# A change to a kernel

A Trainium2 kernel in raw Bass. Each change is traced through the code before it is run; then its result is given, and at the end why.

## The inputs

From the reference program:

~~~python
kernel_name = 'mk_adj_preln_d4_adj_r2_fb45a6'
~~~

The reference program's inputs, by name, type and shape:

~~~text
x: float32 [8, 1024, 128]
adj: int32 [8, 1024, 1024]
L0_gnn_W: float32 [256, 128]
L0_gnn_b: float32 [128]
L1_gnn_W_msg: float32 [128, 128]
L1_gnn_W_upd: float32 [128, 128]
L1_gnn_bias: float32 [128]
L2_gnn_W: float32 [128, 128]
L2_gnn_a: float32 [1, 256]
L3_gnn_W: float32 [128, 128]
L3_gnn_a: float32 [1, 256]
~~~

## The kernel

This version passes the check below. Parts that the changes do not touch are left out, as marked.

~~~python
from contextlib import ExitStack
import numpy as np
import concourse.bass as bass
from concourse import mybir
DT = mybir.dt
ALU = mybir.AluOpType
ACT = mybir.ActivationFunctionType
AX = mybir.AxisListType
B, N, C = 8, 1024, 128
P = 128
T = N // P
S = 25
SLOTS = 22
# ... lines 14 to 18 left out
Q = N // MEM
PAT = 2 ** MEM
CODE = 128
HALF = N // 2
SLOPE = 0.2
# ... lines 24 to 28 left out
def build(nc, x, adj, w0, b0, w1m, w1u, b1, w2, a2, w3, a3, out):
    f32, f16, bf16, i32, u32, fp8 = DT.float32, DT.float16, DT.bfloat16, DT.int32, DT.uint32, DT.float8e5
    V, A_, G = nc.vector, nc.scalar, nc.gpsimd
# ... lines 32 to 34 left out
    table = [nc.dram_tensor(f"h0_table{i}", [ROWS, C], f32, kind="Internal").ap() for i in range(2)]
    ctx = ExitStack()
    with ctx:
        def sb(name, shape, dt=f32):
            return ctx.enter_context(nc.sbuf_tensor(name, shape, dt))
        def ps(name, shape, dt=f32):
            return ctx.enter_context(nc.psum_tensor(name, shape, dt))
        def sem(name):
            return ctx.enter_context(nc.semaphore(name))
        ident = sb("ident", [P, P])
        ident16 = sb("ident16", [P, P], f16)
        mask_pos = sb("mask_pos", [P, P], bf16)
        mask_neg = sb("mask_neg", [P, P], bf16)
        identb = sb("identb", [P, P], bf16)
        group = sb("group", [P, Q], f16)
        weigh = sb("weigh", [P, 32], f16)
        keep = sb("keep", [P, T, K8])
        sel_a = sb("sel_a", [P, P], bf16)
# ... lines 53 to 62 stand in the diff
        adj_t = [sb(f"adj_t{i}", [P, T, N], f16) for i in range(2)]
        mask = [sb(f"mask{i}", [P, T, N], fp8) for i in range(2)]
        x_lead = sb("x_lead", [P, T, C])
        x_s = sb("x_s", [P, T, C])
        subsets = sb("subsets", [P, PAT, C])
        code_s = [sb(f"code_s{i}", [P, Q]) for i in range(2)]
        code = sb("code", [P, Q])
        top = sb("top", [P, T, K8])
        topi = sb("topi", [P, T, K8], i32)
        idx = [sb(f"idx{i}", [P, T, K8], u32) for i in range(2)]
        rows = [sb(f"rows{i}", [P, SLOTS, C]) for i in range(2)]
        pool = sb("pool", [P, T, C])
        one_hot = [sb(f"one_hot{i}", [P, T, HALF], f16) for i in range(2)]
        h0_hi, h0_lo = sb("h0_hi", [P, T, C], f16), sb("h0_lo", [P, T, C], f16)
        picked = sb("picked", [P, N])
        ones16 = sb("ones16", [P, P], f16)
        upper = sb("upper", [P, P], f16)
        h = sb("h", [P, T, C])
        h_t = sb("h_t", [P, N])
        vmat = sb("vmat", [P, T, C + 1])
# ... lines 83 to 88 stand in the diff
            return flat[:, k * N:(k + 1) * N].rearrange("p (t c) -> p t c", t=T)
        setup = in_e(1, 3).rearrange("p t c -> p (t c)")
        w3_s = setup[:, 7 * P:8 * P]
        w2t = in_e(1, 2)[:, 0, :]
        weigh_f = in_e(1, 2)[:, 1, 0:32]
        zrow = in_e(1, 2)[0:1, 2, :]
        part, upper_f, member = (setup[:, k * P:(k + 1) * P] for k in range(3))
        part_i, member_i = (setup[:, k * P:(k + 1) * P].bitcast(i32) for k in (3, 4))
        member, member_i = member[:, 0:32], member_i[:, 0:32]
        group_i = setup[:, 5 * P:5 * P + Q].bitcast(i32)
        h0_d = in_e(0, 0)
        h0_r = in_e(0, 2)
        upto = [in_e(0, j, f16).rearrange("p t c -> p (t c)") for j in range(T)]
        pool_t = in_e(0, 1).rearrange("p t c -> p (t c)")
# ... lines 103 to 117 left out
        rdeg = sb("rdeg", [P, T])
        sd = sb("sd", [P, T, 2])
        bias1, bias2 = sb("bias1", [P, T]), sb("bias2", [P, T])
        split3 = sb("split3", [P, T, 3], bf16)
        split6 = sb("split6", [P, T, 6], bf16)
        left = sb("left", [P, T])
        left2 = sb("left2", [P, T])
        row = sb("row", [P, N], bf16)
        least = sb("least", [P, 1])
        wmax, zmax, peak, ucol, vcol, empty = (sb(n, [P, T]) for n in
                                               ("wmax", "zmax", "peak", "ucol", "vcol", "empty"))
        rsum = sb("rsum", [P, T])
        ps_d = ps("ps_d", [P, N])
# ... lines 131 to 136 stand in the diff
        s_const = sem("s_const")
        s_wt = sem("s_wt")
        s_wc = sem("s_wc")
        s_wsd = sem("s_wsd")
        s_wsc = sem("s_wsc")
        s_zero = sem("s_zero")
        s_xl = sem("s_xl")
        s_xs = sem("s_xs")
        s_adj = sem("s_adj")
        s_lead = [sem(f"s_lead{i}") for i in range(2)]
        s_lt = sem("s_lt")
        s_at = sem("s_at")
        s_code = sem("s_code")
        s_codes = sem("s_codes")
        s_coded = sem("s_coded")
        s_h0d = sem("s_h0d")
        s_h0r = sem("s_h0r")
        s_h0hi = sem("s_h0hi")
        s_h0lo = sem("s_h0lo")
        s_upto = sem("s_upto")
        s_cnt = sem("s_cnt")
        s_rank = sem("s_rank")
        s_hot = sem("s_hot")
        s_pick = sem("s_pick")
        s_picked = sem("s_picked")
        s_gate = sem("s_gate")
        s_h0 = sem("s_h0")
        s_tab = sem("s_tab")
# ... lines 165 to 170 stand in the diff
        s_p0 = sem("s_p0")
        s_x0 = sem("s_x0")
        s_h = sem("s_h")
        s_ht = sem("s_ht")
        s_htc = sem("s_htc")
        s_hm = sem("s_hm")
        s_up = sem("s_up")
        s_hi, s_rest, s_mid, s_lo = sem("s_hi"), sem("s_rest"), sem("s_mid"), sem("s_lo")
        s_upd = sem("s_upd")
        s_msg = sem("s_msg")
# ... lines 181 to 186 stand in the diff
        s_row = sem("s_row")
        s_rb = sem("s_rb")
        s_rel = sem("s_rel")
        s_peak = sem("s_peak")
        s_z = sem("s_z")
        s_e = sem("s_e")
        s_em = sem("s_em")
        s_o = sem("s_o")
        s_oc = sem("s_oc")
        s_neg = sem("s_neg")
        s_exp = sem("s_exp")
        s_mean, s_meanc = sem("s_mean"), sem("s_meanc")
        s_y = sem("s_y")
        s_out = sem("s_out")
        s_chain = sem("s_chain")
        block = ctx.enter_context(nc.Block())
        units = iter(range(2 * RANKS))
        UNITS_AT = {}
        for place, n in PLACES.items():
            UNITS_AT[place] = [u for _, u in zip(range(n), units)]
        def over_graphs(eng, lead0, body, last):
            lead0()
            body(0, 0, None)
            with eng.Fori(0, (B - 2) // 2) as k:
                body(2 * k + 1, 1, 2 * k)
                body(2 * k + 2, 0, 2 * k + 1)
            body(B - 1, 1, B - 2)
            last()
# ... lines 215 to 221 stand in the diff
            for dst, src in ((b0_s, b0), (b1_s, b1)):
                sp.dma_start(dst[:, :], src.rearrange("(a c) -> a c", a=1).broadcast_to([P, C])).then_inc(s_w, 16)
            def lead(b):
                sp.wait_ge(s_h0, 2 * b)
                sp.dma_start(x_lead[:, :, :], x[b].rearrange("(p t) c -> p t c", t=T)).then_inc(s_xl, 16)
            def put_table(b, par, g):
                sp.wait_ge(s_h0, 2 * b + g + 1)
                sp.dma_start(table[par][0:Q * PAT, :].rearrange("(p g r) c -> g p (r c)", g=2, r=PAT)[g],
                             subsets[:, :, :]).then_inc(s_tab, 16)
            def h0_back(dst, par, done):
                single = table[par][0:Q * PAT, :].rearrange("(t a r) c -> r a t c", a=P // MEM, r=PAT)
                for m in range(MEM):
                    sp.dma_start(dst[m:P:MEM], single[PAT // 2 >> m]).then_inc(done, 16)
# ... lines 235 to 240 left out
            def lead0():
                sp.sem_inc(s_out, 16)
# ... lines 243 to 248 left out
            def body(b, par, d):
# ... lines 250 to 252 left out
                if d is not None:
# ... lines 254 to 260 left out
                if d is not None:
# ... lines 262 to 264 left out
                h0_back(h0_d, par, s_h0d)
                if more:
                    put_table(b + 1, 1 - par, 1)
                if d is not None:
                    dense_out(d)
            def last():
                dense_in(B - 1)
                dense_out(B - 1)
            over_graphs(sp, lead0, body, last)
            sp.wait_ge(s_out, 16 * B + 16)
        @block.gpsimd
        def _(gp):
# ... lines 277 to 279 left out
            G.memset(ident[:, :], 0.0).then_inc(s_iota, 1)
            gp.wait_ge(s_iota, 4)
            G.affine_select(out=ident[:, :], in_=ident[:, :], compare_op=ALU.not_equal, fill=1.0, base=0,
# ... lines 283 to 290 left out
            def gate():
                gp.sem_inc(s_gate, 1)
# ... lines 293 to 295 left out
            def gather(b, par, t):
                slot = t % 2
# ... lines 298 to 300 left out
                for r in range(SLOTS):
                    gp.indirect_dma_start(rows[slot][:, r, :], None, table[par],
                                          bass.IndirectOffsetOnAxis(ap=idx[par][:, t, r:r + 1], axis=0))\
                      .then_inc(s_rows[slot], 16)
# ... lines 305 to 307 left out
                    gate()
                load_pair(b, i)
            def body(b, par, d):
                more = not (isinstance(b, int) and b == B - 1)
                if more:
                    pairs(b + 1, 0)
                    pairs(b + 1, 1)
                gp.wait_ge(s_tab, 32 * b + 32)
                gate()
                gp.wait_ge(s_idx, b + 1)
                gate()
                for t in range(T):
# ... lines 320 to 326 stand in the diff
                        gp.dma_start(adj_s[:, :, :], adj_v[b]).then_inc(s_adj, 16)
            def lead0():
                gp.wait_ge(s_zero, 32)
                for i in range(4):
                    pairs(0, i)
            over_graphs(gp, lead0, body, lambda: None)
        @block.scalar
# ... lines 334 to 343 stand in the diff
                    A_.activation(adj_t[par][:, :, k * P:(k + 1) * P],
                                  ps_t[k % 2][:, :].rearrange("p (j n) -> p j n", j=T), ACT.Copy).then_inc(s_at, 1)
                if k > 0:
                    act.wait_ge(s_code, T * b + k)
                    if k > 2:
                        act.sem_inc(s_gate, 1)
                        act.wait_ge(s_coded, T * b + k - 2)
                    A_.activation(code_s[(k - 1) % 2][:, :], ps_t[(k - 1) % 2][:, :].bitcast(f32)[:, Q:2 * Q],
                                  ACT.Copy).then_inc(s_codes, 1)
            def first_part(b, par):
                act.wait_ge(s_h0r, 64 * b + 64)
                A_.activation(h0_hi[:, :, :], h0_r, ACT.Copy, scale=SCALE).then_inc(s_h0hi, 1)
            def masks(b, par):
                act.wait_ge(s_at, T * b + T)
                act.sem_inc(s_gate, 1)
                for m in range(T):
                    A_.activation(mask[par][:, m, :], adj_t[par][:, m, :], ACT.Copy, scale=FP8_BIG, bias=-FP8_BIG,
                                  saturate=False, accum_out=degsum[par][:, m:m + 1]).then_inc(s_mask, 1)
            def ranks(b, par):
                for j in range(T):
                    act.wait_ge(s_upto, (T - 1) * b + min(j + 1, T - 1))
                    act.wait_ge(s_mask, T * b + j + 1)
                    for half in range(2):
                        act.wait_ge(s_cnt, 2 * T * b + 2 * j + half + 1)
                        A_.activation(adj_t[par][:, j, half * HALF:(half + 1) * HALF], ps_a[:, half, :],
                                      ACT.Copy).then_inc(s_rank, 1)
            def relu_t(d, layer):
                act.wait_ge(s_ht, 3 * d + layer)
                A_.activation(h_t[:, :], ps_d[:, :], ACT.Relu).then_inc(s_htc, 1)
            def rows_of(n, value):
                act.wait_ge(s_spt, value)
# ... lines 375 to 382 stand in the diff
                zbase = 48 * d + (0 if one else 16)
                ebase = 48 * d + (0 if one else 16)
                tile = 32 * d + (0 if one else 16) + u
                slot = u % 2
                k1, k2 = (-1.0, -SLOPE) if one else (1.0, 1.0)
                act.wait_ge(s_z, zbase + (u + 1 if one else 2 * u + 1))
                A_.activation(e_s[half][:, m, :], ps_z[:, slot if one else 0, :], ACT.Exp, scale=k1,
# ... lines 390 to 398 stand in the diff
                    q = half * (T // 2) + n
                    act.wait_ge(s_o, 16 * d + (layer - 2) * 8 + q + 1)
                    A_.activation(att[:, q, :], ps_d[:, (q % 2) * HALF:(q % 2) * HALF + C + 1], ACT.Copy)\
                      .then_inc(s_oc, 1)
            def attention(d, layer, b, par):
                for m in range(T):
                    exps(d, layer, 0, m)
                    if m in (1, 5) and b is not None and layer == 2:
                        lead_tile(b, par, 3 + m // 4)
                for m in range(T):
                    exps(d, layer, 1, m)
                    if m in (1, 5) and b is not None and layer == 2:
                        lead_tile(b, par, 5 + m // 4)
                    if m % 2 == 1:
                        n = m // 2
                        act.wait_ge(s_o, 16 * d + (layer - 2) * 8 + n + 1)
                        A_.activation(att[:, n, :], ps_d[:, (n % 2) * HALF:(n % 2) * HALF + C + 1], ACT.Copy)\
# ... lines 416 to 423 stand in the diff
                    lead_tile(b, par, 0)
                    lead_tile(b, par, 1)
                relu_t(d, 1)
                act.wait_ge(s_hm, d + 1)
                A_.activation(hi[:, :, :], ps_z[:, :, :], ACT.Copy).then_inc(s_hi, 1)
                act.wait_ge(s_rest, d + 1)
                A_.activation(mid[:, :, :], rest[:, :, :], ACT.Copy).then_inc(s_mid, 1)
                if b is not None:
                    lead_tile(b, par, 2)
                if g is not None:
                    masks(g, gpar)
                    ranks(g, gpar)
# ... lines 436 to 439 left out
                if b is not None:
                    lead_tile(b, par, 7)
                act.wait_ge(s_neg, d + 1)
                A_.activation(upd[:, :, :], upd[:, :, :], ACT.Exp).then_inc(s_exp, 1)
# ... lines 444 to 446 left out
                if b is not None:
                    lead_tile(b, par, 8)
                rows_of(6, 3 * d + 3)
                attention(d, 3, b, par)
                act.wait_ge(s_mean, d + 1)
                A_.activation(mean_s, ps_d[:, 0:C], ACT.Copy).then_inc(s_meanc, 1)
            def body(b, par, d):
                more = not (isinstance(b, int) and b == B - 1)
                if d is not None:
                    dense(d, b + 1 if more else None, 1 - par, b, par)
                else:
                    first_part(b, par)
                    masks(b, par)
# ... lines 460 to 465 stand in the diff
            over_graphs(act, lead0, body, lambda: dense(B - 1, None, None, None, None))
        @block.vector
        def _(dve):
            done = [0]
            def mark(ins):
                ins.then_inc(s_chain, 1)
                done[0] += 1
            def step(ins):
                mark(ins)
                dve.wait_ge(s_chain, done[0])
            def clear():
                dve.wait_ge(s_chain, done[0])
                dve.sem_clear(s_chain)
                done[0] = 0
            dve.wait_ge(s_iota, 8)
            mark(V.memset(zrow, 0.0))
            mark(V.memset(inv_n[:, :], 1.0 / N))
            mark(V.memset(vmat[:, :, C:C + 1], 1.0))
            mark(V.memset(row[:, :], 0.0))
            mark(V.tensor_copy(part[:, :], part_i[:, :]))
            mark(V.tensor_copy(member[:, :], member_i[:, :]))
            mark(V.tensor_copy(upper[:, :], upper_f[:, :]))
            mark(V.memset(ones16[:, :], 1.0))
            mark(V.memset(keep[:, :, 0:1], 0.0))
            mark(V.memset(keep[:, :, 1:K8], 1.0))
            mark(V.tensor_copy(ident16[:, :], ident[:, :]))
            mark(V.tensor_copy(identb[:, :], ident[:, :]))
            mark(V.tensor_scalar(mask_pos[:, :], ident[:, :], MASK_GAIN, None, ALU.mult))
            mark(V.tensor_scalar(mask_neg[:, :], ident[:, :], -MASK_GAIN, None, ALU.mult))
            dve.wait_ge(s_chain, done[0])
            mark(V.tensor_scalar(sel_a[:, :], part[:, :], 3.0, None, ALU.is_lt))
            mark(V.scalar_tensor_tensor(group[:, :], part[:, :].rearrange("p (a n) -> p a n", a=1).broadcast_to([P, 2, P]), 1.0,
                                        group_i, ALU.is_lt, ALU.mult))
            step(V.tensor_scalar(sel_b[:, :], part[:, :], 3.0, None, ALU.is_ge))
# ... lines 500 to 504 left out
            step(V.scalar_tensor_tensor(sel_b[:, :], part[:, :], 6.0, sel_b[:, :], ALU.is_lt, ALU.mult))
            V.memset(left[:, :], 0.0).then_inc(s_const, 1)
            dve.wait_ge(s_w, 16 * 9)
            def norm(src, dst):
                for t in range(T):
                    mark(V.bn_stats(st[:, t, :], src[:, t, :]))
                dve.wait_ge(s_chain, done[0])
                for t in range(T):
                    mark(V.bn_aggr(mv[:, t, :], st[:, t, :]))
                dve.wait_ge(s_chain, done[0])
# ... lines 515 to 520 left out
                for t in range(T - 1):
                    mark(V.tensor_scalar(dst[:, t, :], src[:, t, :], mv[:, t, 0:1], y0[:, t:t + 1],
# ... lines 523 to 529 left out
            def lead_subsets(b, g):
                if g == 1 or not (isinstance(b, int) and b == 0):
                    dve.wait_ge(s_tab, 32 * b + 16 * g)
                    dve.sem_inc(s_gate, 1)
                mark(V.memset(subsets[:, 0, :], 0.0))
                for m in range(MEM):
                    mark(V.tensor_scalar(subsets[:, PAT // 2 >> m, :], x_lead[:, MEM * g + m, :], 0.0, None, ALU.max))
                dve.wait_ge(s_chain, done[0])
                step(V.tensor_tensor(subsets[:, 3, :], subsets[:, 1, :], subsets[:, 2, :], ALU.max))
                step(V.tensor_tensor(subsets[:, 5:8, :], subsets[:, 1:4, :], subsets[:, 4:5, :].broadcast_to([P, 3, C]),
                                     ALU.max))
                V.tensor_tensor(subsets[:, 9:16, :], subsets[:, 1:8, :], subsets[:, 8:9, :].broadcast_to([P, 7, C]),
                                ALU.max).then_inc(s_h0, 1)
            def tops(b, t):
# ... lines 544 to 547 left out
                dve.sem_inc(s_gate, 1)
# ... lines 549 to 552 left out
            def indices(b, par):
                step(V.tensor_copy(topi[:, :, :], top[:, :, :]))
                mark(V.tensor_scalar(subset[:, :, :], topi[:, :, :], PAT - 1, None, ALU.bitwise_and))
                step(V.tensor_scalar(count[:, :, :], topi[:, :, :], 4, 7, ALU.arith_shift_right, ALU.bitwise_and))
                mark(V.tensor_scalar(topi[:, :, :], topi[:, :, :], 3, 0xFFF0, ALU.arith_shift_right, ALU.bitwise_and))
# ... lines 558 to 571 left out
            def rest_of_h0(b):
                dve.wait_ge(s_h0hi, b + 1)
                V.scalar_tensor_tensor(h0_lo[:, :, :], h0_r, SCALE, h0_hi[:, :, :], ALU.mult, ALU.subtract)\
                 .then_inc(s_h0lo, 1)
# ... lines 576 to 583 left out
            def hot(b, par, u):
                rank, half = SLOTS + 1 + u // 2, u % 2
                V.tensor_scalar(one_hot[u % 2][:, :, :], adj_t[par][:, :, half * HALF:(half + 1) * HALF], rank + 0.5,
# ... lines 587 to 591 left out
            def take(b, par, u):
                half = slice(u % 2 * HALF, (u % 2 + 1) * HALF)
                dve.wait_ge(s_pick, 2 * RANKS * b + u + 1)
                if u < 2:
                    V.tensor_copy(picked[:, half], ps_a[:, u % 2, :]).then_inc(s_picked, 1)
                else:
                    V.tensor_tensor(picked[:, half], picked[:, half], ps_a[:, u % 2, :], ALU.max).then_inc(s_picked, 1)
# ... lines 599 to 603 left out
            def layer0_in(d):
                dve.wait_ge(s_pt, d + 1)
                dve.sem_inc(s_gate, 1)
                dve.wait_ge(s_picked, 2 * RANKS * (d + 1))
                V.scalar_tensor_tensor(pool_t, picked[:, :], 1.0 / SCALE, ps_z[:, :, :].rearrange("p a n -> p (a n)"),
                                       ALU.mult, ALU.max).then_inc(s_poolt, 1)
            def layer0(d):
                dve.wait_ge(s_p0, d + 1)
                step(V.tensor_tensor(upd[:, :, :], ps_d[:, :].rearrange("p (t c) -> p t c", t=T),
                                     b0_s[:, None, :].broadcast_to([P, T, C]), ALU.add))
                dve.wait_ge(s_xs, 16 * d + 16)
                mark(V.scalar_tensor_tensor(x_s[:, :, :], upd[:, :, :], 0.0, x_s[:, :, :], ALU.max, ALU.add))
                dve.wait_ge(s_chain, done[0])
            def normed(d, layer):
                norm(x_s, h).then_inc(s_h, 1)
                dve.wait_ge(s_chain, done[0])
            def message_parts(d):
                dve.wait_ge(s_hi, d + 1)
                V.tensor_tensor(rest[:, :, :], ps_z[:, :, :].rearrange("p a (t c) -> p (a t) c", t=T // 2), hi[:, :, :],
# ... lines 623 to 625 left out
            def layer1(d, par):
                dve.wait_ge(s_up, d + 1)
                step(V.tensor_tensor(upd[:, :, :], ps_d[:, :].rearrange("p (t c) -> p t c", t=T),
                                     b1_s[:, None, :].broadcast_to([P, T, C]), ALU.add))
                dve.wait_ge(s_mask, T * d + T)
                step(V.tensor_scalar(rdeg[:, :], degsum[par][:, :], 1.0 / FP8_BIG, float(N), ALU.mult, ALU.add))
                step(V.tensor_scalar(rdeg[:, :], rdeg[:, :], 1.0, None, ALU.max))
                step(V.reciprocal(rdeg[:, :], rdeg[:, :]))
                dve.wait_ge(s_msg, d + 1)
                for t in range(T):
                    mark(V.scalar_tensor_tensor(upd[:, t, :], ps_z[:, t // 4, (t % 4) * C:(t % 4 + 1) * C],
                                                rdeg[:, t:t + 1], upd[:, t, :], ALU.mult, ALU.add))
                dve.wait_ge(s_chain, done[0])
                step(V.scalar_tensor_tensor(x_s[:, :, :], upd[:, :, :], 0.0, x_s[:, :, :], ALU.max, ALU.add))
            def parts(col, dst, at):
                step(V.tensor_copy(dst[:, :, at], col))
                step(V.tensor_tensor(left[:, :], col, dst[:, :, at], ALU.subtract))
# ... lines 643 to 655 stand in the diff
                dve.wait_ge(s_oc, 16 * d + (layer - 1) * 8)
                if layer == 2:
                    step(V.tensor_scalar(left[:, :], att[:, :, C], 0.0, None, ALU.is_equal))
                    step(V.tensor_tensor(rsum[:, :], att[:, :, C], left[:, :], ALU.add))
                else:
                    step(V.tensor_tensor(rsum[:, :], att[:, :, C], empty[:, :], ALU.add))
                step(V.reciprocal(rsum[:, :], rsum[:, :]))
                step(V.tensor_tensor(att[:, :, 0:C], att[:, :, 0:C],
                                     rsum[:, :, None].broadcast_to([P, T, C]), ALU.mult))
            def layer2_logits(d):
                logits(d, 2)
                mark(V.tensor_scalar(bias1[:, :], sd[:, :, 1], -1.0, None, ALU.mult))
                mark(V.tensor_scalar(bias2[:, :], sd[:, :, 1], -SLOPE, None, ALU.mult))
                parts(sd[:, :, 0], split3, 0).then_inc(s_sp, 1)
            def layer2_end(d):
                attended(d, 2)
                V.tensor_scalar(upd[:, :, :], att[:, :, 0:C], 0.0, None, ALU.min).then_inc(s_neg, 1)
                dve.wait_ge(s_exp, d + 1)
                step(V.scalar_tensor_tensor(upd[:, :, :], att[:, :, 0:C], 0.0, upd[:, :, :], ALU.max, ALU.add))
                step(V.scalar_tensor_tensor(x_s[:, :, :], upd[:, :, :], -1.0, x_s[:, :, :], ALU.add, ALU.add))
            def layer3_peaks(d):
                logits(d, 3)
                mark(V.tensor_copy(bias1[:, :], sd[:, :, 1]))
                mark(V.tensor_scalar(bias2[:, :], sd[:, :, 1], SLOPE, None, ALU.mult))
                parts(sd[:, :, 1], split3, 0).then_inc(s_sp, 1)
                dve.wait_ge(s_rb, d + 1)
                step(V.tensor_reduce(least[:, :], ps_d[:, :], AX.X, ALU.min))
                step(V.tensor_scalar(rel, ps_d[:, :], least[:, 0:1], 1.0, ALU.subtract, ALU.add))
                dve.wait_ge(s_adj, 16 * d + 16)
                for t in range(T):
                    mark(V.tensor_tensor_reduce(out=e_s[t // 4][:, 2 * (t % 4):2 * (t % 4) + 2, :], in0=adj_s[:, t, :],
                                                in1=rel, scale=1.0, scalar=0.0, op0=ALU.mult,
                                                op1=ALU.max, accum_out=wmax[:, t:t + 1]))
                dve.wait_ge(s_chain, done[0])
                mark(V.tensor_scalar(empty[:, :], wmax[:, :], 0.5, None, ALU.is_lt))
                step(V.tensor_scalar(zmax[:, :], wmax[:, :], -1.0, least[:, 0:1], ALU.add, ALU.add))
                step(V.tensor_tensor(zmax[:, :], zmax[:, :], sd[:, :, 0], ALU.add))
                step(V.scalar_tensor_tensor(peak[:, :], zmax[:, :], SLOPE, zmax[:, :], ALU.mult, ALU.max))
                mark(V.tensor_tensor(ucol[:, :], sd[:, :, 0], peak[:, :], ALU.subtract))
                V.scalar_tensor_tensor(vcol[:, :], sd[:, :, 0], SLOPE, peak[:, :], ALU.mult, ALU.subtract).then_inc(s_peak, 1)
                dve.wait_ge(s_peak, d + 1)
                dve.wait_ge(s_chain, done[0])
                step(parts(ucol[:, :], split6, 0))
                parts(vcol[:, :], split6, 3).then_inc(s_sp, 1)
            def layer3_end(d):
                attended(d, 3)
                step(V.tensor_tensor(x_s[:, :, :], att[:, :, 0:C], x_s[:, :, :], ALU.add))
                dve.wait_ge(s_meanc, d + 1)
                for t in range(T):
                    i = V.scalar_tensor_tensor(x_s[:, t, :], mean_s, empty[:, t:t + 1], x_s[:, t, :],
                                               ALU.mult, ALU.add)
                    if t < T - 1:
                        mark(i)
                    else:
                        i.then_inc(s_y, 1)
                dve.wait_ge(s_chain, done[0])
            def body(b, par, d):
# ... lines 713 to 734 left out
                if d is None:
                    rest_of_h0(b)
# ... lines 737 to 739 left out
                        take(b, par, u)
                    lead_norm(nxt)
                    for t in range(T):
                        tops(nxt, t)
                        if t >= 2:
                            pooled(b, t - 2)
                    indices(nxt, 1 - par)
                    lead_subsets(nxt, 0)
                    lead_subsets(nxt, 1)
                    pooled(b, T - 2)
                else:
                    layer0_in(d)
# ... lines 752 to 764 stand in the diff
                    normed(d, 2)
                    pooled(b, 1)
                    layer2_logits(d)
                    combine(d, 2, beside2)
                    pooled(b, 3)
                    layer2_end(d)
                    normed(d, 3)
                    if more:
                        tops(nxt, 6)
                    takes(b, par, "norm3")
                    pooled(b, 4)
                    layer3_peaks(d)
# ... lines 777 to 797 left out
                layer1(d, 1)
                normed(d, 2)
                layer2_logits(d)
                combine(d, 2, lambda u: None)
                layer2_end(d)
                normed(d, 3)
                layer3_peaks(d)
                combine(d, 3, lambda u: None)
                layer3_end(d)
            over_graphs(dve, lead0, body, finish)
        @block.tensor
        def _(pe):
# ... lines 810 to 816 stand in the diff
            mm(ps_d[:, 2:4], w3_s, a3_s[:, :], start=True, stop=True).then_inc(s_wsd, 1)
            pe.wait_ge(s_wsc, 2)
            def transposes(src, dst):
                for t in range(T):
                    last = nc.tensor.transpose(dst(t), src[:, t, :], ident[:, :])
# ... lines 822 to 827 stand in the diff
                if k < T:
                    if k % 2 == 0:
                        i = k // 2
                        pe.wait_ge(s_lead[i % 2], 32 * b + 16 * (i // 2) + 16)
                    if not (isinstance(b, int) and T * b + k < 2):
                        pe.wait_ge(s_coded, T * b + k - 1)
                    for j in range(T):
                        last = nc.tensor.transpose(ps_t[k % 2][:, j * P:(j + 1) * P],
                                                   adj_l[:, k % 4, j * P:(j + 1) * P], ident16[:, :])
                    last.then_inc(s_lt, 1)
                if k > 0:
                    n = k - 1
                    codes = ps_t[n % 2][:, :].bitcast(f32)
                    pe.wait_ge(s_at, T * b + n + 1)
                    for j in range(T):
                        at = adj_t[par][:, j, n * P:(n + 1) * P]
                        mm(codes[:, 32 * j:32 * j + 32], at, weigh[:, :], start=True, stop=True)
                    for j in range(T):
                        at = adj_t[par][:, j, n * P:(n + 1) * P]
                        mm(codes[:, Q + 32 * j:Q + 32 * j + 32], at, weigh[:, :], start=True, stop=False)
                        last = mm(codes[:, Q + 32 * j:Q + 32 * j + 32], ones16[:, :], group[:, 32 * j:32 * j + 32],
                                  start=False, stop=True)
                    last.then_inc(s_code, 1)
            def count(b, par):
                if not (isinstance(b, int) and b == 0):
                    pe.wait_ge(s_picked, 2 * RANKS * b)
                for j in range(T):
                    if j > 0:
                        pe.wait_ge(s_upto, (T - 1) * b + j)
                    for half in range(2):
                        at = slice(half * HALF, (half + 1) * HALF)
                        if j > 0:
                            pe.wait_ge(s_rank, 2 * T * b + 2 * (j - 1) + half + 1)
                        last = mm(ps_a[:, half, :], upper[:, :], adj_t[par][:, j, at], start=True, stop=(j == 0))
                        if j > 0:
                            last = mm(ps_a[:, half, :], ones16[:, :], upto[j][:, at], start=False, stop=True)
                        last.then_inc(s_cnt, 1)
            def pick(b, u, quarters=range(4)):
                for q in quarters:
                    if q == 0:
                        pe.wait_ge(s_hot, 2 * RANKS * b + u + 1)
                        if not (isinstance(b, int) and b == 0 and u < 2):
                            pe.wait_ge(s_picked, 2 * RANKS * b + u - 1)
                    for j in (2 * q, 2 * q + 1):
                        for k, part_k in enumerate((h0_hi, h0_lo)):
                            last = mm(ps_a[:, u % 2, :], part_k[:, j, :], one_hot[u % 2][:, j, :],
                                      start=(j == 0 and k == 0), stop=(j == T - 1 and k == 1))
                    if q == 3:
                        last.then_inc(s_pick, 1)
# ... lines 877 to 892 stand in the diff
                transposes(h, to_d).then_inc(s_ht, 1)
                pe.wait_ge(s_htc, 3 * d + layer)
            def project(dst, w):
                for t in range(T):
                    last = mm(dst(t), h_t[:, t * P:(t + 1) * P], w, start=True, stop=True)
                return last
            def layer1_in(d):
                h_transposes(d, 1)
                project(to_z, w1m_s[:, :]).then_inc(s_hm, 1)
                project(to_d, w1u_s[:, :]).then_inc(s_up, 1)
            def layer1(d):
                pe.wait_ge(s_adj, 16 * d + 16)
                pe.wait_ge(s_lo, d + 1)
                for j in range(T):
                    for i in range(T):
                        for k, part_k in enumerate((hi, mid, lo)):
# ... lines 909 to 919 stand in the diff
                    last = nc.tensor.transpose(ps_zb[0:n, t * P:(t + 1) * P], split[:, t, 0:n], identb[:, :])
                last.then_inc(s_spt, 1)
                pe.wait_ge(s_row, value)
            def unit(par, slot, gain, sel, row, half, m):
                at = slice(half * HALF, (half + 1) * HALF)
                mm(ps_z[:, slot, :], sel[:, :], row[:, at], start=True, stop=False)
                mm(ps_z[:, slot, :], gain[:, :], mask[par][:, m, at], start=False, stop=True).then_inc(s_z, 1)
            def sums(d, layer, half, n):
                q = half * (T // 2) + n
                if n == 0:
                    pe.wait_ge(s_em, 32 * d + (layer - 2) * 16 + (half + 1) * T)
                o = 16 * d + (layer - 2) * 8 + q
                if q >= 2:
                    pe.wait_ge(s_oc, o - 1)
                for m in range(T):
                    last = mm(ps_d[:, (q % 2) * HALF:(q % 2) * HALF + C + 1], e_s[half][:, m, n * P:(n + 1) * P],
# ... lines 936 to 944 stand in the diff
                    unit(par, u % 2, mask_neg, sel_a, row, u // T, u % T)
                    if b is not None and u % 4 == 1:
                        lead_tile(b, par, 3 + u // 4)
                    if u >= T + 1 and u % 2 == 1:
                        sums(d, 2, 0, (u - T) // 2)
# ... lines 950 to 958 stand in the diff
                last.then_inc(s_rb, 1)
                if b is not None:
                    lead_tile(b, par, T)
                if g is not None:
                    picks(g, "peaks")
                part_rows(3 * d + 3, split6, 6)
                for u in range(2 * T):
                    e = 64 * d + 32 + 2 * u
                    if u >= 1:
                        pe.wait_ge(s_e, e - 1)
                    unit(par, 0, mask_pos, sel_a, row, u // T, u % T)
                    if u >= 1:
                        pe.wait_ge(s_e, e)
                    unit(par, 1, mask_pos, sel_b, row, u // T, u % T)
                    if g is not None and u >= 2 and (u - 2) // 4 < len(UNITS_AT["layer3"]):
# ... lines 974 to 979 left out
                for m in range(T):
                    last = mm(ps_d[:, 0:C], inv_n[:, :], vmat[:, m, 0:C], start=(m == 0), stop=(m == T - 1))
                last.then_inc(s_mean, 1)
            def dense(d, par, b, g):
                layer0(d, par)
                if b is not None:
# ... lines 986 to 988 left out
                if b is not None:
                    lead_tile(b, par, 2)
                layer1(d)
                if g is not None:
                    count(g, 1 - par)
                layer2(d, par, b)
                if b is not None:
                    lead_tile(b, par, 7)
                if g is not None:
                    picks(g, "norm3")
                layer3(d, par, b, g)
            def body(b, par, d):
                more = not (isinstance(b, int) and b == B - 1)
                if d is not None:
                    dense(d, 1 - par, b + 1 if more else None, b)
                else:
                    count(b, par)
                    for u in range(2 * RANKS):
# ... lines 1007 to 1012 stand in the diff
            over_graphs(pe, lead0, body, lambda: dense(B - 1, 1, None, None))
_INS = ["x", "adj", "L0_gnn_W", "L0_gnn_b", "L1_gnn_W_msg", "L1_gnn_W_upd", "L1_gnn_bias", "L2_gnn_W",
        "L2_gnn_a", "L3_gnn_W", "L3_gnn_a"]
def kernel(**inputs):
    import concourse.bacc as bacc
    from concourse.bass_utils import run_bass_kernel_spmd
    nc = bacc.Bacc("TRN2", target_bir_lowering=False, num_devices=1)
    arrays, args = {}, []
    for name in _INS:
        a = np.ascontiguousarray(inputs[name])
        arrays[f"in_{name}"] = a
        args.append(nc.dram_tensor(f"in_{name}", a.shape, DT.from_np(a.dtype), kind="ExternalInput").ap())
    args.append(nc.dram_tensor("out_x", (B, N, C), DT.float32, kind="ExternalOutput").ap())
# ... lines 1026 to 1028 left out
~~~

## The check

Each version is built for the chip and then run in the instruction-level simulator with its race detector on. The run must end, and the outputs must be finite and agree with the reference within bounds. A version can fail by a data race, a semaphore race, a deadlock, NaN or inf, wrong values, a read of memory that it has not written, or a refusal by the build. The simulator fills memory that was never written with NaN and refuses most reads of bytes that still belong to an earlier tile. The race detector takes semaphore waits and drains, with what follows from them, as order. Queue order serves between TensorE's matmuls and transposes, except in the row-tile case below; on another engine it does not order a compute instruction's write after an earlier compute instruction's read, whatever the distance. It also counts as data races, when nothing orders them, two engines on one PSUM bank and 32-partition quadrant, reads included; two matmuls from different row tiles of one tiling mode into one bank and quadrant; and two Pool instructions in which different Q7 cores both read or both write the same 16 partitions, the cores being counted from each operand's start partition. A wait on an engine's compute instruction covers its earlier compute instructions. Most reads of SBUF or PSUM bytes last written under another tensor's name are refused, padding included.

## Change 1, to the kernel above

~~~diff
--- before.py
+++ after.py
@@ -53,10 +53,10 @@
         sel_b = sb("sel_b", [P, P], bf16)
         inv_n = sb("inv_n", [P, P])
         w0_s = sb("w0_s", [P, 2, C])
-        w1m_s, w1u_s, w2_s = (sb(n, [P, C]) for n in ("w1m_s", "w1u_s", "w2_s"))
-        w3t = sb("w3t", [P, C])
+        w1m_s, w1u_s = (sb(n, [P, C]) for n in ("w1m_s", "w1u_s"))
+        w2_s, w3t = sb("w2_s", [P, C + 2]), sb("w3t", [P, C + 2])
         a2_s, a3_s = sb("a2_s", [P, 2]), sb("a3_s", [P, 2])
-        w2sd, w3sd = sb("w2sd", [P, 2]), sb("w3sd", [P, 2])
+        w2sd, w3sd = w2_s[:, C:C + 2], w3t[:, C:C + 2]
         b0_s, b1_s = sb("b0_s", [P, C]), sb("b1_s", [P, C])
         adj_s = sb("adj_s", [P, T, N], f16)
         adj_l = sb("adj_l", [P, 4, N], f16)
@@ -83,6 +83,7 @@
         att = sb("att", [P, T, C + 1])
         e_s = [sb(f"e_s{i}", [P, T, HALF]) for i in range(2)]
         e_two = sb("e_two", [P, 2, HALF])
+        e_two4 = [e_two[:, 0, :], e_two[:, 1, :], h_t[:, 0:HALF], h_t[:, HALF:N]]
         rel = e_two[:, :, :].rearrange("p a n -> p (a n)")
         def in_e(i, k, dt=f32):
             flat = e_s[i][:, :, :].rearrange("p t n -> p (t n)").bitcast(dt)
@@ -131,6 +132,8 @@
         ps_z = ps("ps_z", [P, 2, HALF])
         ps_a = ps("ps_a", [P, 2, HALF])
         ps_t = [ps(f"ps_t{i}", [P, N], f16) for i in range(2)]
+        pv_d = ps_d[:, :].rearrange("p (a n) -> p a n", a=2)[:, :, 0:2 * (C + 2)].rearrange("p a (k c) -> p a k c", k=2)
+        pv_z = ps_z[:, :, 0:2 * (C + 2)].rearrange("p a (k c) -> p a k c", k=2)
         ps_zb = ps_z[0:6, 1, :].bitcast(bf16)
         s_w = sem("s_w")
         s_iota = sem("s_iota")
@@ -165,6 +168,7 @@
         s_idx = sem("s_idx")
         s_rows = [sem(f"s_rows{i}") for i in range(2)]
         s_pool = sem("s_pool")
+        s_h0p = sem("s_h0p")
         s_pt = sem("s_pt")
         s_h0t = sem("s_h0t")
         s_poolt = sem("s_poolt")
@@ -181,6 +185,7 @@
         s_x1 = sem("s_x1")
         s_mask = sem("s_mask")
         s_pv = sem("s_pv")
+        s_sd = sem("s_sd")
         s_vm = sem("s_vm")
         s_sp = sem("s_sp")
         s_spt = sem("s_spt")
@@ -215,7 +220,7 @@
         @block.sync
         def _(sp):
             for dst, src in ((w0_s[:, :, :], w0.rearrange("(k p) c -> p k c", p=P)), (w1m_s[:, :], w1m),
-                             (w1u_s[:, :], w1u), (w2_s[:, :], w2), (w3_s, w3)):
+                             (w1u_s[:, :], w1u), (w2_s[:, 0:C], w2), (w3_s, w3)):
                 sp.dma_start(dst, src).then_inc(s_w, 16)
             for dst, src in ((a2_s, a2), (a3_s, a3)):
                 sp.dma_start(dst[:, :], src.rearrange("a (k c) -> (a c) k", k=2), allow_slow_non_contiguous=True).then_inc(s_w, 16)
@@ -320,7 +325,7 @@
                     gather(b, par, t)
                     if more and t in (2, 3):
                         pairs(b + 1, t)
-                    if t == 5:
+                    if t == 6:
                         if d is not None:
                             gp.wait_ge(s_peak, d + 1)
                             gate()
@@ -334,10 +339,10 @@
         def _(act):
             act.wait_ge(s_wt, 2)
             A_.activation(w2t, ps_d[:, 0:P], ACT.Copy).then_inc(s_wc, 1)
-            A_.activation(w3t[:, :], ps_d[:, P:2 * P], ACT.Copy).then_inc(s_wc, 1)
+            A_.activation(w3t[:, 0:C], ps_d[:, P:2 * P], ACT.Copy).then_inc(s_wc, 1)
             act.wait_ge(s_wsd, 2)
-            A_.activation(w2sd[:, :], ps_d[:, 0:2], ACT.Copy).then_inc(s_wsc, 1)
-            A_.activation(w3sd[:, :], ps_d[:, 2:4], ACT.Copy).then_inc(s_wsc, 1)
+            A_.activation(w2sd, ps_d[:, 0:2], ACT.Copy).then_inc(s_wsc, 1)
+            A_.activation(w3sd, ps_d[:, 2:4], ACT.Copy).then_inc(s_wsc, 1)
             def lead_tile(b, par, k):
                 if k < T:
                     act.wait_ge(s_lt, T * b + k + 1)
@@ -375,8 +380,12 @@
                 A_.activation(row[0:n, :], ps_zb[0:n, :], ACT.Copy).then_inc(s_row, 1)
             def vmats(d, layer):
                 act.wait_ge(s_pv, 2 * d + layer - 1)
-                A_.activation(vmat[:, :, 0:C], ps_d[:, :].rearrange("p (t c) -> p t c", t=T), ACT.Copy)\
-                  .then_inc(s_vm, 1)
+                for part, tiles in ((pv_z, sd[:, T // 2:T, :]), (pv_d, sd[:, 0:T // 2, :])):
+                    A_.activation(tiles.rearrange("p (a k) c -> p a k c", a=2), part[:, :, :, C:C + 2], ACT.Copy)\
+                      .then_inc(s_sd, 1)
+                for part, tiles in ((pv_z, vmat[:, T // 2:T, 0:C]), (pv_d, vmat[:, 0:T // 2, 0:C])):
+                    A_.activation(tiles.rearrange("p (a k) c -> p a k c", a=2), part[:, :, :, 0:C], ACT.Copy)\
+                      .then_inc(s_vm, 1)
             def exps(d, layer, half, m):
                 one = layer == 2
                 u = half * T + m
@@ -390,9 +399,9 @@
                               bias=bias1[:, m:m + 1]).then_inc(s_e, 1)
                 if not one:
                     act.wait_ge(s_z, zbase + 2 * u + 2)
-                if u >= 2:
-                    act.wait_ge(s_em, tile - 1)
-                A_.activation(e_two[:, slot, :], ps_z[:, slot if one else 1, :], ACT.Exp, scale=k2,
+                if u >= 4:
+                    act.wait_ge(s_em, tile - 3)
+                A_.activation(e_two4[u % 4], ps_z[:, slot if one else 1, :], ACT.Exp, scale=k2,
                               bias=bias2[:, m:m + 1]).then_inc(s_e, 1)
             def sums(d, layer, half):
                 for n in range(T // 2):
@@ -416,8 +425,6 @@
                           .then_inc(s_oc, 1)
                 sums(d, layer, 1)
             def dense(d, b, par, g, gpar):
-                act.wait_ge(s_pt, d + 1)
-                A_.activation(h_t[:, :], ps_d[:, :], ACT.Copy).then_inc(s_h0t, 1)
                 if g is not None:
                     first_part(g, gpar)
                 if b is not None:
@@ -460,6 +467,8 @@
                     ranks(b, par)
                     for k in range(T + 1):
                         lead_tile(b + 1, 1 - par, k)
+                act.wait_ge(s_h0p, b + 1)
+                A_.activation(h_t[:, :].rearrange("p (a n) -> p a n", a=2), ps_z[:, :, :], ACT.Copy).then_inc(s_h0t, 1)
             def lead0():
                 for k in range(T + 1):
                     lead_tile(0, 0, k)
@@ -643,13 +652,13 @@
                 step(V.tensor_copy(dst[:, :, at + 1], left[:, :]))
                 return V.tensor_tensor(dst[:, :, at + 2], left[:, :], dst[:, :, at + 1], ALU.subtract)
             def logits(d, layer):
-                dve.wait_ge(s_pv, 2 * d + layer - 1)
-                step(V.tensor_copy(sd[:, :, :], ps_z[:, 0, 0:2 * T].rearrange("p (t k) -> p t k", k=2)))
+                dve.wait_ge(s_sd, 4 * d + 2 * (layer - 1))
+                dve.sem_inc(s_gate, 1)
             def combine(d, layer, beside):
                 for u in range(2 * T):
                     half, m = u // T, u % T
                     dve.wait_ge(s_e, 64 * d + (layer - 2) * 32 + 2 * u + 2)
-                    V.tensor_tensor(e_s[half][:, m, :], e_s[half][:, m, :], e_two[:, u % 2, :],
+                    V.tensor_tensor(e_s[half][:, m, :], e_s[half][:, m, :], e_two4[u % 4],
                                     ALU.min if layer == 2 else ALU.max).then_inc(s_em, 1)
                     beside(u)
             def attended(d, layer):
@@ -752,13 +761,13 @@
                     if more:
                         lead_norm(nxt)
                     layer0(d)
-                    rest_of_h0(b)
                     normed(d, 1)
                     if more:
                         tops(nxt, 0)
                     message_parts(d)
                     if more:
                         tops(nxt, 1)
+                    rest_of_h0(b)
                     sums_upto(b, par)
                     pooled(b, 0)
                     layer1(d, 1 - par)
@@ -810,7 +819,7 @@
             mm = nc.tensor.matmul
             pe.wait_ge(s_w, 16 * 9)
             pe.wait_ge(s_const, 1)
-            nc.tensor.transpose(ps_d[:, 0:P], w2_s[:, :], ident[:, :]).then_inc(s_wt, 1)
+            nc.tensor.transpose(ps_d[:, 0:P], w2_s[:, 0:C], ident[:, :]).then_inc(s_wt, 1)
             nc.tensor.transpose(ps_d[:, P:2 * P], w3_s, ident[:, :]).then_inc(s_wt, 1)
             pe.wait_ge(s_wc, 2)
             mm(ps_d[:, 0:2], w2t, a2_s[:, :], start=True, stop=True).then_inc(s_wsd, 1)
@@ -822,6 +831,8 @@
                 return last
             def to_d(t):
                 return ps_d[:, t * P:(t + 1) * P]
+            def of_projected(t):
+                return (pv_d if t < T // 2 else pv_z)[:, t % 4 // 2, t % 2, :]
             def to_z(t):
                 return ps_z[:, t // 4, (t % 4) * P:(t % 4 + 1) * P]
             def lead_tile(b, par, k):
@@ -877,16 +888,20 @@
             def picks(b, place):
                 for u in UNITS_AT[place]:
                     pick(b, u)
+            def h0_in(b, d):
+                pe.wait_ge(s_h0d, 64 * b + 64)
+                transposes(h0_d, to_z).then_inc(s_h0p, 1)
+                pe.wait_ge(s_h0t, b + 1)
+                if d is not None:
+                    pe.wait_ge(s_meanc, d + 1)
+                for t in range(T):
+                    mm(to_d(t), h_t[:, t * P:(t + 1) * P], w0_s[:, 0, :], start=(t % 4 == 0), stop=False)
             def layer0(d, par):
                 pe.wait_ge(s_pool, T * d + T)
-                pe.wait_ge(s_h0d, 64 * d + 64)
-                transposes(h0_d, to_d)
                 transposes(pool, to_z).then_inc(s_pt, 1)
-                pe.wait_ge(s_h0t, d + 1)
                 pe.wait_ge(s_poolt, d + 1)
                 for t in range(T):
-                    mm(to_d(t), h_t[:, t * P:(t + 1) * P], w0_s[:, 0, :], start=True, stop=False)
-                    last = mm(to_d(t), pool_t[:, t * P:(t + 1) * P], w0_s[:, 1, :], start=False, stop=True)
+                    last = mm(to_d(t), pool_t[:, t * P:(t + 1) * P], w0_s[:, 1, :], start=False, stop=(t % 4 == 3))
                 last.then_inc(s_p0, 1)
             def h_transposes(d, layer):
                 pe.wait_ge(s_h, 3 * d + layer)
@@ -909,11 +924,11 @@
                             last = mm(to_z(j), adj_s[:, i, j * P:(j + 1) * P], part_k[:, i, :],
                                       start=(i == 0 and k == 0), stop=(i == T - 1 and k == 2))
                 last.then_inc(s_msg, 1)
-            def attention_in(d, layer, w, wsd):
+            def attention_in(d, layer, w):
                 h_transposes(d, layer)
                 for t in range(T):
-                    mm(ps_z[:, 0, 2 * t:2 * t + 2], h_t[:, t * P:(t + 1) * P], wsd, start=True, stop=True)
-                project(to_d, w).then_inc(s_pv, 1)
+                    last = mm(of_projected(t), h_t[:, t * P:(t + 1) * P], w, start=True, stop=True)
+                last.then_inc(s_pv, 1)
             def part_rows(value, split, n):
                 pe.wait_ge(s_sp, value)
                 for t in range(T):
@@ -936,9 +951,10 @@
                               vmat[:, m, :], start=(m == 0), stop=(m == T - 1))
                 last.then_inc(s_o, 1)
             def layer2(d, par, b):
-                attention_in(d, 2, w2_s[:, :], w2sd[:, :])
+                attention_in(d, 2, w2_s[:, :])
+                pe.wait_ge(s_vm, 4 * d + 1)
                 part_rows(3 * d + 1, split3, 3)
-                pe.wait_ge(s_vm, 2 * d + 1)
+                pe.wait_ge(s_vm, 4 * d + 2)
                 for u in range(2 * T):
                     if u >= 2:
                         pe.wait_ge(s_e, 64 * d + 2 * (u - 1))
@@ -950,9 +966,10 @@
                 for n in range(T // 2):
                     sums(d, 2, 1, n)
             def layer3(d, par, b, g):
-                attention_in(d, 3, w3t[:, :], w3sd[:, :])
+                attention_in(d, 3, w3t[:, :])
+                pe.wait_ge(s_vm, 4 * d + 3)
                 part_rows(3 * d + 2, split3, 3)
-                pe.wait_ge(s_vm, 2 * d + 2)
+                pe.wait_ge(s_vm, 4 * d + 4)
                 for half in range(2):
                     last = mm(ps_d[:, half * HALF:(half + 1) * HALF], sel_a[:, :],
                               row[:, half * HALF:(half + 1) * HALF], start=True, stop=True)
@@ -1007,6 +1024,7 @@
                         pick(b, u)
                     for k in range(T + 1):
                         lead_tile(b + 1, 1 - par, k)
+                h0_in(b, d)
             def lead0():
                 for k in range(T + 1):
                     lead_tile(0, 0, k)
~~~

### Trace

**Step 1. Hunks.**
- Weights: `w2_s`, `w3t` widen to C+2; `w2sd`, `w3sd` become their last two columns.
- `e_two4`: four half-rows, two of `e_two` and two of `h_t`.
- `pv_d`, `pv_z`: views of 260 columns in each bank of `ps_d`, `ps_z`.
- New semaphores `s_h0p`, `s_sd`.
- Pool: the `adj_s` load moves from t==5 to t==6.
- Act: `vmats` does four copies; `exps` uses four slots; the `h_t` copy for layer 0 moves to the end of `body`; the `s_pt` wait goes.
- Vector: `logits` waits `s_sd`; `combine` reads `e_two4`; `rest_of_h0` moves after `tops(nxt, 1)`.
- PE: `of_projected`, `h0_in`, split `layer0`, fused `attention_in`, new `s_vm` counts.

**Step 2. Weights.** The DMA fills `w2_s[:, 0:C]`, and `w3t[:, 0:C]` comes from `ps_d`. The last two columns come from the Act copies that raise `s_wsc`. PE has `pe.wait_ge(s_wsc, 2)` before any 130-column use, so all 130 columns are written first. Space is unchanged: 16 bytes leave and 16 arrive.

**Step 3. Projection into PSUM.** For t=0..3, `of_projected` gives `pv_d` (0,0),(0,1),(1,0),(1,1); for t=4..7 the same in `pv_z`. Columns 0:130 and 130:260 end at byte 1040 of a 2048-byte bank, so each output stays in one bank. Every matmul has start=True. The Trainium skill's PSUM page says the second start in a bank clears bits, not data, and nothing accumulates here, so both results survive. Act reads pv_z into tiles 4:8 and pv_d into 0:4 with `"p (a k) c -> p a k c"`: t=5 is a=0,k=1 on both sides, t=6 is a=1,k=0. The order matches. Operands have three free dimensions, fp32, and Act may read PSUM.

**Step 4. Counts of `s_sd` and `s_vm`.** Each layer adds two to each, so four per graph. Layer 2 at d=0: `s_sd` 2, `s_vm` 1 then 2; layer 3: 4, then 3 and 4. At d=7: 30 and 32. `4 * d + 2 * (layer - 1)` gives 2, 4, 30, 32. These agree.
Does `part_rows` hit `ps_zb` (bank 1 of `ps_z`) while Act reads it? `pe.wait_ge(s_vm, 4 * d + 1)` follows both `sd` copies and the pv_z vmat copy; the one copy still running reads `ps_d`, another bank. The units and the `sel_a` matmuls into `ps_d` come after 4d+2 or 4d+4.
`part_rows` needs `s_sp`, which needs `logits`, which needs `vmats`. This requires Act to run `vmats` before `rows_of`; those calls are in left-out lines (436 to 446), so only their order there is unseen.

**Step 5. `sd` under a new writer.** Act writes `sd` after `s_pv`. The vector engine's readers (`ucol`, `vcol`, `bias1`, `bias2` among them) precede its `norm(...).then_inc(s_h, 1)`, which PE awaits in `h_transposes` before projecting. The write after read is ordered through `s_h` and `s_pv`. The vector read waits on `s_sd`.

**Step 6. Four exp slots.** u=4 waits `tile - 3` = base+1, meaning combine 0 is done, the last reader of slot 0. u=9: base+6, combine 5, slot 1. u=15: base+12, combine 11. The reader uses `e_two4[u % 4]`, the same index.
For u=2,3 no wait exists: can `h_t` still be read by PE? `exps` waits on `s_z`, raised by units issued after the projection on PE, so the projection is complete. Earlier vector reads of `h_t` by layer 2's combine: `relu_t(d, 3)` waits `s_ht`, after `s_h`, after those combines. In layer 3, `rel` covers both halves of `e_two`; `s_z` there follows `part_rows(3 * d + 3)` and the second `s_sp`, after the `rel` readers. All closed.

**Step 7. `h0_in`, the transposes.** Body b: wait `s_h0d` 64b+64 (four DMAs of 16 per graph), then transpose into `ps_z`. Are Act's exps still reading `ps_z`? The layer-3 sums waited on all `s_em`, each combine waited on its `s_e`, so those reads are over. In body 0 nothing else has `ps_z`.
Act then copies to `h_t` after `s_h0p` b+1; combines 14 and 15 reading `h_t` are covered by the same `s_em` wait ahead of the transposes. `to_z(t)` puts tile t at a=t//4, matching `(a n)` in `h_t`. PE waits `s_h0t` b+1 before its matmuls and before `transposes(pool, to_z)`, so `ps_z` is free again.

**Step 8. `h0_in`, the accumulation.** start at t=0 and t=4 clears each bank's bits; t=1..3 find clear bits and overwrite. In `layer0` start=False adds to all. Does another start hit `ps_d` in between? After `h0_in(b, d)` the next body opens with `dense`, whose first call `layer0` writes only `ps_z` first. None does. Readers of `ps_d`: `pe.wait_ge(s_meanc, d + 1)` covers Act's mean copy and its earlier `att` copies. With d=None, `s_wsc` closed the setup copies.

**Step 9. Deadlock around `h0_in`.** Act does the mean copy before waiting on `s_h0p`, and PE issues `last.then_inc(s_mean, 1)` before. The sync engine's `h0_back(h0_d...)` may wait on hidden lines 262 to 264; what body b's printed vector and Pool lines wait on is raised before `h0_in` on PE. In body 0 the lead tiles also precede it. No cycle in printed lines.

**Step 10. Removed `s_pt` wait.** `first_part` overwrites `h0_hi`, read by picks of graph b-1. Act has waited `s_h0p` at the end of body b-1, raised after the picks shown there. That replaces the old cover.

**Step 11. Pool move.** Gather 6 reuses slot 0, so it needs pooled(b,4), which the vector engine issues before `layer3_peaks`. Then Pool waits `s_peak`; gather 7 follows. Nothing shown before the peaks needs gather 7. The new `adj_s` is needed only in the next body.

**Step 12. `rest_of_h0` moved.** It reads `h0_r` (flat 2048:3072 of `e_s[0]`), and `upto[4]`, `upto[5]` lie on those bytes. Vector queue order does not cover a later write, and `normed`'s chain wait no longer stands between. `sums_upto`'s body is left out, so a wait there cannot be read. `s_h0lo` is raised by this very read and is awaited in no printed line. Whether `rest` aliases `h0_r` is also unprinted. No printed line shows a fault.

**Step 13. Weighing.** No printed access is unordered and no count disagrees. The riskiest new access is the `h_t` write by the end-of-body copy, closed by the PE `s_em` wait ahead of `s_h0p`. The residual risk is a data race at the moved `rest_of_h0`, then a deadlock from Act's hidden order. The forecast is that the version passes.

Verdict before the run: it passes the check (chance of passing: 80 in 100).

### Result

The version passed the check.

## Why change 1 passed

A near version failed with a data race:

~~~text
PsumBankConflict: PSUM bank conflict (core 0): Activation READ(ps_z) and the earlier DVE READ(ps_z) both use PSUM bank 2, partitions 0-31, and nothing orders them: the earlier instruction is DVE instruction #437 and engine Activation is only synchronized with DVE instructions through #435.
Prior Instruction I-5149 : DVE TensorCopy wait:S[s_pv]>=R[DVE_tmp_5146] out=[dt.float32@sd_set+8:[[16, 128], [1, 8]]] in=[dt.float32@ps_z_set+128:[[1024, 128], [512, 2], [130, 2], [1, 2]]]  update:S[s_chain]++1
[cut]
~~~

From that version to this one:

~~~diff
--- before.py
+++ after.py
@@ -186,4 +186,5 @@
         s_mask = sem("s_mask")
         s_pv = sem("s_pv")
+        s_sd = sem("s_sd")
         s_vm = sem("s_vm")
         s_sp = sem("s_sp")
@@ -380,4 +381,7 @@
             def vmats(d, layer):
                 act.wait_ge(s_pv, 2 * d + layer - 1)
+                for part, tiles in ((pv_z, sd[:, T // 2:T, :]), (pv_d, sd[:, 0:T // 2, :])):
+                    A_.activation(tiles.rearrange("p (a k) c -> p a k c", a=2), part[:, :, :, C:C + 2], ACT.Copy)\
+                      .then_inc(s_sd, 1)
                 for part, tiles in ((pv_z, vmat[:, T // 2:T, 0:C]), (pv_d, vmat[:, 0:T // 2, 0:C])):
                     A_.activation(tiles.rearrange("p (a k) c -> p a k c", a=2), part[:, :, :, 0:C], ACT.Copy)\
@@ -649,8 +653,6 @@
                 return V.tensor_tensor(dst[:, :, at + 2], left[:, :], dst[:, :, at + 1], ALU.subtract)
             def logits(d, layer):
-                dve.wait_ge(s_pv, 2 * d + layer - 1)
-                for part, tiles in ((pv_z, sd[:, T // 2:T, :]), (pv_d, sd[:, 0:T // 2, :])):
-                    mark(V.tensor_copy(tiles.rearrange("p (a k) c -> p a k c", a=2), part[:, :, :, C:C + 2]))
-                dve.wait_ge(s_chain, done[0])
+                dve.wait_ge(s_sd, 4 * d + 2 * (layer - 1))
+                dve.sem_inc(s_gate, 1)
             def combine(d, layer, beside):
                 for u in range(2 * T):
~~~

In the passing version, after the projection of layer 2 or 3 (`attention_in`) lands in `ps_z` and `ps_d`, only the Activation engine reads it. `vmats` waits on `s_pv`, then copies columns `C:C + 2` into `sd` and columns `0:C` into `vmat`, all four copies on one queue. The vector engine does not read this result from PSUM: `logits` waits with `dve.wait_ge(s_sd, 4 * d + 2 * (layer - 1))` and reads `sd` from SBUF.

In the near version `logits` waited on the same `s_pv` and ran `V.tensor_copy` out of `pv_z` and `pv_d` itself, while `vmats` read the same banks after the same wait. `s_pv` orders each reader behind the projection, but neither reader behind the other. The message names the vector side exactly: I-5149, waiting on `s_pv`, reading `ps_z` and writing `sd` at offset 8, which is tile 4. The Activation read is likely the `pv_z` copy into `vmat`; the message does not print it.

The deciding rule is in the check and the message: two engines on one bank and quadrant, reads included. The Trainium skill's PSUM page agrees, reporting measured collisions for ScalarE reads against VectorE reads, disjoint columns included. On a chip, not run.

The next user of bank 1 of `ps_z`, `part_rows`, is held by `pe.wait_ge(s_vm, 4 * d + 1)`, or `4 * d + 3` in layer 3.

The trace in hindsight. Steps 3 to 5 carried the verdict: all four copies sit on Activation, the counts 30 and 32 at d=7 recount correctly, and the vector engine reads `sd` behind `s_sd`. They never state the risk that the near version shows, an Activation read beside a vector read of one bank; step 4 tests PE against Activation only, and step 13 ranks the `h_t` write as riskiest. Step 4 leaned on the unseen order of `vmats` and `rows_of`, step 9 on hidden waits of the sync engine, step 11 on the left-out reuse wait in `gather`, and step 12 left `sums_upto` open. The pass settles those doubts for the simulator: no race or deadlock was reported there.

To carry over. When a fused matmul puts two results into one PSUM bank, check whether two engines evacuate them behind the same semaphore: that wait orders each behind the matmul but not the two reads against each other, and reads of one bank and quadrant collide too.
